# A change to a kernel

A Trainium2 kernel in raw Bass. Each change is traced through the code before it is run; then its result is given, and at the end why.

## The inputs

The reference program's inputs, by name, type and shape:

~~~text
x: float32 [16, 128, 256]
ctx_2048: float32 [16, 128, 256]
mask_BxSxS2_ff0: float32 [16, 128, 128]
g_xattn: float32 [4]
g_ffn: float32 [4]
L0_xattn_Wq: float32 [512, 256]
L0_xattn_Wk: float32 [256, 64]
L0_xattn_Wv: float32 [256, 64]
L0_xattn_Wsk: float32 [256, 64]
L0_xattn_Wsv: float32 [256, 64]
L0_xattn_Wo: float32 [256, 256]
L0_ffn_router_w: float32 [8, 256]
L0_ffn_w1: float32 [8, 256, 128]
L0_ffn_w2: float32 [8, 256, 128]
L0_ffn_w3: float32 [8, 128, 256]
L1_xattn_gamma: float32 []
L1_ffn_gate_w: float32 [8, 256]
L1_ffn_expert_w: float32 [8, 256, 256]
L1_ffn_expert_b: float32 [8, 256]
L2_xattn_wq: float32 [256, 256]
L2_xattn_bq: float32 [256]
L2_xattn_wk: float32 [256, 256]
L2_xattn_bk: float32 [256]
L2_xattn_wv: float32 [256, 256]
L2_xattn_bv: float32 [256]
L2_xattn_wo: float32 [256, 256]
L2_xattn_bo: float32 [256]
L2_ffn_factors: float32 [8, 256, 256]
L2_ffn_bias: float32 [256]
L3_ffn_w12: float32 [8, 256, 256]
L3_ffn_w3: float32 [8, 256, 128]
L3_ffn_router_w: float32 [8, 256]
L3_ffn_expert_bias: float32 [8]
L3_ffn_sw1: float32 [1024, 256]
L3_ffn_sw2: float32 [1024, 256]
L3_ffn_sw3: float32 [256, 1024]
~~~

## The kernel

This version passes the check below. Parts that the changes do not touch are left out, as marked.

~~~python
import numpy as np
from contextlib import ExitStack
import concourse.bass as bass
from concourse import mybir
F32 = mybir.dt.float32
BF16 = mybir.dt.bfloat16
F32R = mybir.dt.float32r
U32 = mybir.dt.uint32
I32 = mybir.dt.int32
ALU = mybir.AluOpType
ACT = mybir.ActivationFunctionType
AX = mybir.AxisListType
NB = 16
T = 128
C = 256
NC = C // 128
# ... lines 17 to 40 left out
    def __init__(self, sem, per, credit=0, base=0):
        self.sem, self.per, self.credit = sem, per, base + credit
        self.given = credit
    def at(self, item, k):
        return item * self.per + (k + self.credit)
def bass_program(nc, a, out, n_stages=8):
    ctx = ExitStack()
    with ctx:
# ... lines 49 to 55 left out
        def bank(n, k=1):
            return psum[:, 512 * n:512 * (n + k)]
# ... lines 58 to 66 left out
        x_done = Flag(sem("x_done"), 1)
# ... lines 68 to 93 left out
        ctxT = sb("ctxT", [128, 2, NC, T])
        q_f_at = here()
        q_f = sb("q_f", [128, 2, C])
        kv_f = sb("kv_f", [128, 2, 2, 128])
# ... lines 98 to 180 left out
        msk = q_f[:].rearrange("p s (w t) -> p s w t", w=2)
# ... lines 182 to 186 left out
        fsum = kv_f[:].rearrange("p s c k -> p (s c k)").rearrange("p (c n) -> p c n", c=NC)
# ... lines 188 to 191 left out
        def over(at, name, shape, dt=F32):
# ... lines 193 to 196 left out
        xnTh = over(q_f_at, "xnTh", [128, 2, NC, 2 * T], F32R)
# ... lines 198 to 281 left out
        xs = nc.dram_tensor("xs", (TOP_E * REGION + TOP_E * T, C), F32, kind="Internal").ap()
        ys = nc.dram_tensor("ys", (N_TILES * T, C), F32, kind="Internal").ap()
        eb_in, eb_out, eb_loaded = sem("eb_in"), sem("eb_out"), sem("eb_loaded")
        eb_split = Flag(sem("eb_split"), 5, 1)
        factors = PT[:, 2048:6144]
        fsum_ready = sem("fsum_ready")
        escr = nc.dram_tensor("escr", (3, TOP_E * C), BF16, kind="Internal").ap()
        kscr = nc.dram_tensor("kscr", (NB, 3, 128, C), BF16, kind="Internal").ap()
        qscr = nc.dram_tensor("qscr", (2, 3, 128, C), BF16, kind="Internal").ap()
        ends = {}
        w1_high, w1_low, w3_high, w3_low = sem("w1_high"), sem("w1_low"), sem("w3_high"), sem("w3_low")
        w_loaded = {k: sem(f"w_loaded{k}") for k in (1, 3, 4, 5)}
        prep_w = Flag(sem("prep_w"), 0)
        f = {}
        shared = {}
        def stage_flags(s, names, n_items=NB):
            for n, per, credit in names:
                count = NB // 2 if n[-1] in "01" else NB if (n, per, credit) in LN else n_items
                if (n, credit) not in shared:
                    shared[n, credit] = [sem(n + (f"_{credit}" if credit else "")), 0]
                entry = shared[n, credit]
                f[s, n] = Flag(entry[0], per, credit, entry[1])
                entry[1] += per * count
        given = set()
        def give(eng, keys):
            for key in keys:
                fl = f.get(key)
                if fl and fl.given and (key[1], fl.given) not in given:
                    given.add((key[1], fl.given))
                    eng.sem_inc(fl.sem, fl.given)
        LN = [("stats", 1, 0), ("mv", 1, 0), ("veps", 1, 0), ("rstd", 1, 0), ("xn", 1, 0)]
        stage_flags(0, [
            ("ctx_loaded0", 16, 0), ("ctx_loaded1", 16, 0),
            ("stats", 1, 0), ("mv", 1, 0), ("veps", 1, 0), ("rstd", 1, 0), ("xn", 1, 0), ("xnT_psum", 1, 0), ("xnT", 1, 0),
            ("qkv_psum", 1, 0), ("qkv", 2, 0), ("qparts", 4, 0), ("kparts", 4, 0), ("placed", len(VALUE_ROWS), 0),
            ("kT_psum", 1, 0), ("qT_psum", 2, 0), ("qkT", 3, 0),
            ("sq", 5, 0), ("mx", 5, 0), ("mparts", 4, 0), ("mxT_psum", 1, 0), ("mxT", 1, 0),
            ("st", 4, 0), ("p", 4, 0), ("pv", 1, 0), ("pvc", 1, 0), ("pvT", 1, 0), ("rden", 1, 0), ("on", 1, 0), ("oT_psum", 1, 0), ("oT", 1, 0), ("y", 1, 0)])
        UP_RING, DISTANCE = 4, 3
        def ff_flags(s):
            names = LN + [("xnT_psum", 1, 0), ("xnT", 1, 0), ("y", {3: 4, 5: 1, 7: 8}[s], 4 if s == 7 else 0),
                          ("acc", {3: 17, 5: 1, 7: 1}[s], {3: 8, 5: 2, 7: 2}[s])]
            if s == 5:
                names += [("bias", 4, 0)]
            else:
                names += [("lg_psum", 1, 0), ("lg", 1, 1), ("xnTh", 1, 0), ("xnTl", 1, 0)]
            if s == 3:
                names += [("route", 7, 0), ("tanh", 1, 0), ("mparts", 4, 0), ("mxT_psum", 1, 0), ("mxT", 1, 0), ("pv", 1, 0)]
            if s == 7:
                names += [(n, 8, 0) for n in ("hh", "hl", "up", "silu")] + [("h", 8, UP_RING)]
            stage_flags(s, names, NB // 2)
        STEPS_R = 13
        def per_tile(name, per=1):
            return Flag(sem(name), per)
        fr_stats, fr_mv, fr_rstd, fr_xn = per_tile("fr_stats"), per_tile("fr_mv"), per_tile("fr_rstd", 3), per_tile("fr_xn")
        fr_xT_psum, fr_xT, fr_lg_psum, fr_lg = per_tile("fr_xT_psum"), per_tile("fr_xT"), per_tile("fr_lg_psum"), per_tile("fr_lg")
        route = per_tile("fr_route", STEPS_R)
        th_ready, place_psum = per_tile("th_ready"), per_tile("place_psum")
        count_psum, table_ready, zeroed = sem("count_psum"), sem("table_ready"), sem("zeroed")
        scattered = [sem(f"scattered{k}") for k in range(4)]
        gathered = [sem(f"gathered{k}") for k in range(4)]
        combined, summed, weighed = per_tile("combined"), per_tile("summed"), per_tile("weighed", 2)
        xt_in = [sem(f"xt_in{k}") for k in range(8)]
        y_out = [sem(f"y_out{k}") for k in range(3)]
        R7 = Flag(route.sem, 18, 0, STEPS_R * (NB // 2))
        th7, place7 = Flag(th_ready.sem, 1, 0, NB // 2), Flag(place_psum.sem, 1, 0, NB // 2)
        r7_stats, r7_mv, r7_rstd, r7_xn = (Flag(fl.sem, n, 0, NB * fl.per) for fl, n in ((fr_stats, 2), (fr_mv, 2), (fr_rstd, 4), (fr_xn, 2)))
        r7_xT_psum, r7_xT, r7_lg_psum, r7_lg = (Flag(fl.sem, 1, 0, NB) for fl in (fr_xT_psum, fr_xT, fr_lg_psum, fr_lg))
        combined7, summed7 = Flag(combined.sem, 1, 0, NB), Flag(summed.sem, 1, 0, NB)
        tile_flags = ["xT_psum", "xT", "xTl", "up", "silu", "uh", "qT_psum", "hh", "hl", "pvT", "pvc"]
        stage_flags(1, [(n, 1, 0) for n in tile_flags], N_TILES)
        tile_flags7 = ["xT_psum", "xT", "qT_psum", "q_psum", "k_psum", "pvc", "pvT", "mxT_psum", "oT", "oT_psum", "on"]
        stage_flags(2, LN + [("parts", 4, 0), ("q_stored0", 16, 0), ("q_stored1", 16, 0), ("v_loaded0", 16, 0), ("v_loaded1", 16, 0), ("v", 1, 0),
                             ("sq", 4, 0), ("mx", 4, 0), ("mparts", 4, 0), ("mxT_psum", 1, 0), ("mxT", 2, 0), ("st", 4, 0), ("p", 4, 0),
                             ("pv", 1, 0), ("rden", 1, 0), ("on", 1, 0)])
        sel2_in = sem("sel2_in")
        k_in2, q_in2 = ([sem(f"{n}_in2_{u}") for u in range(3)] for n in "kq")
        ff_flags(3)
        stage_flags(4, LN + [("ctx_loaded0", 16, 0), ("ctx_loaded1", 16, 0), ("msk_loaded0", 32, 0), ("msk_loaded1", 32, 0), ("msk", 2, 0), ("quant", 6, 0), ("xT_psum", 1, 0), ("xT", 1, 0), ("q_psum", 1, 0), ("k_psum", 1, 0),
                             ("qdve", 3, 0), ("k", 2, 0), ("qT_psum", 1, 0), ("qT", 1, 0), ("sq", 1, 0), ("mx", 2, 0), ("mparts", 4, 0),
# ... lines 362 to 368 stand in the diff
            def __init__(self, st, base, names, weights, buffers):
                self.st, self.base = st, base
                (self.t_psum, self.t_high, self.t_low, self.u_psum, self.u_silu, self.u_h, self.h_psum, self.h_high, self.h_low,
                 self.d_psum, self.d_out) = (f[st, n] for n in names)
                self.wh, self.wl = weights
                self.xt, self.xTh, self.xTl, self.silt, self.ht, self.hTh, self.hTl, self.yt = buffers
            def loaded(self, j):
                return 16 * (j // 8 + 1 + (self.base and (N_TILES - j % 8 + 7) // 8))
            def stored(self, n):
                return 16 * (n + self.base * (N_TILES // 3))
        L1 = TileLoop(1, 0, tile_flags, (w1h, w1l), (xt, xTh, xTl, silt, ht, hTh1, hTl1, yt))
        L7 = TileLoop(8, 1, tile_flags7, (w7h, w7l), (xt7, xTh7, xTl7, silt7, ht7, hTh7, hTl7, yt7))
        ends[0] = (x_done.sem, NB)
        ends[1] = (L1.d_out.sem, L1.d_out.at(N_TILES, 0))
        for s in (3, 5, 7):
            fl = f[s, "acc"]
            ends[s] = (fl.sem, fl.at(NB // 2, 0))
        for n, s in enumerate((2, 4, 6)):
            ends[s] = (x_done.sem, NB * (n + 2))
        block = ctx.enter_context(nc.Block())
        def plain(eng):
            eng.sem_inc(waited, 1)
        def s0_sp_first(sp):
            for b in range(2):
                sp.dma_start(ctxT[:, b], a["ctxT"][:, b]).then_inc(f[0, f"ctx_loaded{b}"].sem, 16)
        def s0_sp(sp):
            F = lambda n: f[0, n]
            def load(b, s):
                sp.dma_start(ctxT[:, s], a["ctxT"][:, b]).then_inc(F(f"ctx_loaded{s}").sem, 16)
            def clear(q):
                if q > 0:
                    sp.wait_ge(zeroed, 16 * q)
                else:
                    sp.wait_ge(zero_ready, 2)
                if q < NB:
                    rows = xs[0:TOP_E * REGION].rearrange("(e q p) d -> q p e d", e=TOP_E, p=T)[q]
                else:
                    rows = xs[TOP_E * REGION:].rearrange("(e p) d -> p e d", p=T)
                sp.dma_start(rows, qpad[:, 0:8].rearrange("p h w -> p (h w)").unsqueeze(1).to_broadcast([T, TOP_E, C])).then_inc(zeroed, 16)
            def weights(k):
                m = 10240 // W13_PIECES
                sp.dma_start(arena[:, m * k:m * (k + 1)], a["w13"][:, m * k:m * (k + 1)]).then_inc(w_loaded[1], 16)
            for n in range(NB - 2):
                sp.wait_ge(F("qkv_psum").sem, F("qkv_psum").at(n, 1))
                load(n + 2, n % 2)
                if n >= 1:
                    clear(n - 1)
                if n % 3 == 2:
                    weights(n // 3)
            for q in range(NB - 3, NB + 1):
                clear(q)
        def front_stats(dve, t):
            sl = 2 + t % 2
            dve.wait_ge(x_done.sem, t + 1)
            if t >= 2:
                dve.wait_ge(fr_xn.sem, fr_xn.at(t - 2, 1))
            nc.vector.bn_stats(stats[:, sl], x[:, t]).then_inc(fr_stats.sem, 1)
            dve.wait_ge(fr_stats.sem, fr_stats.at(t, 1))
            nc.vector.bn_aggr(mv[:, sl], stats[:, sl]).then_inc(fr_mv.sem, 1)
        def front_rstd(pool, t):
            sl = 2 + t % 2
            P = nc.gpsimd
            pool.wait_ge(fr_mv.sem, fr_mv.at(t, 1))
            P.tensor_scalar(veps[:, sl], mv[:, sl, 1:2], EPS_LN, None, ALU.add).then_inc(fr_rstd.sem, 1)
            pool.wait_ge(fr_rstd.sem, fr_rstd.at(t, 1))
            P.tensor_tensor(rstd[:, sl], veps[:, sl], minus_half[:], ALU.pow).then_inc(fr_rstd.sem, 1)
            pool.wait_ge(fr_rstd.sem, fr_rstd.at(t, 2))
            P.tensor_scalar(nmr[:, t % 2], mv[:, sl, 0:1], rstd[:, sl], -1.0, ALU.mult, ALU.mult).then_inc(fr_rstd.sem, 1)
        def front_apply(act, t):
            sl = 2 + t % 2
            act.wait_ge(fr_rstd.sem, fr_rstd.at(t, 3))
            if t >= 4:
                act.wait_ge(scattered[t % 4], 32 * (t // 4))
            nc.scalar.activation(xn1[:, t % 4], x[:, t], ACT.Identity, scale=rstd[:, sl], bias=nmr[:, t % 2]).then_inc(fr_xn.sem, 1)
        def front_transpose(pe, t):
            pe.wait_ge(fr_xn.sem, fr_xn.at(t, 1))
            if t >= 1:
                pe.wait_ge(fr_lg.sem, fr_lg.at(t - 1, 1))
            if t >= 2:
                pe.wait_ge(route.sem, route.at(t // 2 - 1, 8))
# ... lines 449 to 679 left out
        def s0_dve(dve):
# ... lines 681 to 687 left out
            def q_view(s):
                return q_f[:, s].rearrange("p (h d) -> p h d", d=D0)
# ... lines 690 to 789 left out
        def s0_act(act):
# ... lines 791 to 800 left out
            def body(i, s, half_i):
# ... lines 802 to 838 left out
                if among(m):
                    wait("qkv_psum", m, 1)
                    A.activation(q_f[:, s], bank(0)[:, 128:384], ACT.Copy, scale=float(D0) ** -0.5).then_inc(F("qkv").sem, 1)
                    if among(b):
                        wait("placed", b, len(VALUE_ROWS))
                    A.copy(kv_f[:, s], bank(0).rearrange("p (c k) -> p c k", c=4)[:, 0:4:3, :]).then_inc(F("qkv").sem, 1)
            s0_turns(act, body)
        def s0_pe(pe):
# ... lines 847 to 859 left out
            def project(m, s, turn):
                wait(f"ctx_loaded{s}", turn, 16)
# ... lines 862 to 864 left out
                for c in range(NC):
                    t = MM(bank(0)[:, 0:384], ctxT[:, s, c], w0c[:, c], start=False, stop=(c == NC - 1), skip_group_check=True)
# ... lines 867 to 1006 left out
        def s0_pool(pool):
# ... lines 1008 to 1013 left out
            def k_split(n, s):
                kf = kv_f[:, s, :, 0:64].rearrange("p c (h d) -> p c h d", d=D0)
# ... lines 1016 to 1029 left out
            def place_values(b, s):
# ... lines 1031 to 1033 left out
                for k, (r0, c, blk, tiles) in enumerate(VALUE_ROWS):
                    if k:
                        wait("placed", b, k)
                    src = kv_f[32 * blk:32 * blk + 32, s, c, 64:128].rearrange("p (h d) -> p h d", d=D0)
# ... lines 1038 to 1157 left out
                nc.scalar.copy(xnTh[:, s], bank(0).rearrange("p (c t) -> p c t", c=NC)).then_inc(F("xnTh").sem, 1)
# ... lines 1159 to 1228 left out
            dve.wait_ge(F("xnTh").sem, F("xnTh").at(b, 1))
# ... lines 1230 to 1338 left out
            pe.wait_ge(F("xnTh").sem, F("xnTh").at(n, 1))
# ... lines 1340 to 1614 left out
        def tiles_sp(sp, L):
            def load(j):
                if j < N_TILES:
                    sl = j % 8
                    if j >= 8:
                        sp.wait_ge(L.t_psum.sem, L.t_psum.at(j - 8, 1))
                    row = sp.value_load(table[0:1, 0, j:j + 1], min_val=0, max_val=TOP_E * REGION + (TOP_E - 1) * T)
                    sp.dma_start(L.xt[:, sl], xs[bass.ds(row, T)]).then_inc(xt_in[sl], 16)
# ... lines 1623 to 1628 left out
            for j in range(6):
                load(j)
            if L.st == 1:
                sp.dma_start(wq_n, a["w4n"].rearrange("p (w o c) -> p w o c", w=2, o=2)).then_inc(w_loaded[4], 16)
            for j in range(N_TILES):
                load(j + 6)
# ... lines 1635 to 2164 left out
        def s4_sp(sp):
            F = lambda n: f[4, n]
            def load(b, s):
                sp.dma_start(ctxT[:, s], a["ctxT"][:, b]).then_inc(F(f"ctx_loaded{s}").sem, 16)
                sp.dma_start(msk[:, s, 0], a["mask"][:, b]).then_inc(F(f"msk_loaded{s}").sem, 16)
                sp.dma_start(msk[:, s, 1], a["maskT"][:, b]).then_inc(F(f"msk_loaded{s}").sem, 16)
            load(0, 0)
            load(1, 1)
            with sp.Fori(0, NB // 2 - 1) as i:
                for u in range(2):
# ... lines 2175 to 2177 left out
                    load(i * 2 + (u + 2), u)
# ... lines 2179 to 2376 left out
        def s4_pe(pe):
# ... lines 2378 to 2386 left out
            def project_values(b, s, turn):
                wait(f"ctx_loaded{s}", turn, 16)
                for c in range(2):
                    MM(bank(1)[:, C:2 * C], ctxT[:, s, c], wvT[:, c], start=(c == 0), stop=(c == 1))
            def project_keys(s):
                for g in range(2):
                    for c in range(2):
                        t = MM(bank(2)[:, 128 * g:128 * (g + 1)], wkT[:, c, g], ctxT[:, s, c], start=(c == 0), stop=(c == 1))
# ... lines 2395 to 2414 left out
                    plain(pe)
                for r in range(4):
                    wait("p", p, r // 2 + 1)
                    for g in range(4):
                        t = MM(bank(3)[32 * g:32 * (g + 1), 128 * r:128 * (r + 1)], v4[:, s, 4 * g + r], ptv[:, r, g],
                               start=(r == 0), stop=(r == 3), skip_group_check=True)
                t.then_inc(F("pv").sem, 1)
            def transpose_values(p):
                wait("pvc", p, 1)
                plain(pe)
                for r in range(4):
                    t = nc.tensor.transpose(bank(3)[:, 128 * r:128 * (r + 1)], bc_sb[:, 128 * r:128 * (r + 1)], ident[:])
                t.then_inc(F("pvT").sem, 1)
            def transpose_o(p):
                wait("oquant", p, 6)
                for c in range(2):
                    t = nc.tensor.transpose(bank(3).bitcast(BF16)[:, 512 + 128 * c:512 + 128 * (c + 1)], qo[:, 128 * c:128 * (c + 1)], identb[:])
                t.then_inc(F("oT_psum").sem, 1)
            def output(p):
                wait("oT", p, 1)
                for c in range(2):
                    t = MM(bank(3)[:, 0:C], qoT[:, c], qwT[:, 1, c], start=(c == 0), stop=(c == 1))
                t.then_inc(F("y").sem, 1)
            def first():
                transpose_x(0)
                project_values(0, 0, 0)
                project_keys(0)
                project(0)
                transpose_q(0)
            def body(pp, p, b, n, m, s, turn):
                if n is not None:
                    project_values(n, 1 - s, turn + s)
                wait("msk", b, 2)
                wait("p", b, -1)
                add_mask(s, 0, 0)
                if pp is not None:
                    transpose_o(pp)
                wait("p", b, 0)
                add_mask(s, 0, 1)
                if pp is not None:
                    output(pp)
                wait("k", b, 2)
                wait("qT", b, 1)
                for g in range(4):
                    for r in range(4):
                        t = MM(bank(4 + r)[:, 128 * g:128 * (g + 1)], qT4[32 * r:32 * r + 32, s, g], kT4[32 * r:32 * r + 32, s, g // 2], start=False, stop=True, skip_group_check=True)
                t.then_inc(F("sq").sem, 1)
                if p is not None:
                    values(p, 1 - s)
                if n is not None:
                    transpose_x(n)
                    project_keys(1 - s)
                    project(n)
                for k in range(2):
                    wait("mx", b, k + 1)
                    add_mask(s, 1, k)
                wait("mparts", b, 4)
                plain(pe)
                nc.tensor.transpose(bank(0).bitcast(BF16)[0:48, 0:128], mxp4[:].rearrange("p r h -> p (r h)"), identb[:]).then_inc(F("mxT_psum").sem, 1)
                if p is not None:
                    transpose_values(p)
                wait("mxT", b, 1)
                for r in range(4):
                    for g in range(4):
                        MM(bank(4 + r)[:, 128 * g:128 * (g + 1)], sel4[:, 4 * r + g], mxq4[:], start=False, stop=False, skip_group_check=True)
                if n is not None:
                    transpose_q(n)
                for g in range(4):
                    for r in range(4):
                        t = MM(bank(4 + r)[:, 128 * g:128 * (g + 1)], kT4[32 * r:32 * r + 32, s, g // 2], qT4[32 * r:32 * r + 32, s, g], start=False, stop=True, skip_group_check=True)
                t.then_inc(F("st").sem, 1)
            def last():
                if n_stages > 5:
                    ff_front_pe(5, pe, 0, 0)
                transpose_o(NB - 2)
                output(NB - 2)
                values(NB - 1, 1)
                transpose_values(NB - 1)
                transpose_o(NB - 1)
                output(NB - 1)
# ... lines 2495 to 2500 stand in the diff
            return f[6, RAW_SLOTS[b % 4]]
# ... lines 2502 to 2508 stand in the diff
                sp.dma_start(w7_raw[b % 4], a["w7"][:, b * W7C:(b + 1) * W7C]).then_inc(raw_in(b).sem, 16)
            for b in range(2):
                load(b)
                load_rows(b)
                load_w(b)
            sp.wait_ge(fsum_ready, 8)
            for b in range(2, 4):
# ... lines 2516 to 2529 stand in the diff
            def apply(b):
                ln_apply(6, dve, b, b % 2, xn[:, b % 2, 0])
            for b in range(2):
                ln_stats(6, dve, b, None, b)
            apply(0)
            ln_stats(6, dve, 2, None, 0)
            apply(1)
            for b in range(NB):
                if b < NB - 2:
                    dve.wait_ge(F("s_psum").sem, F("s_psum").at(b, 1))
                    apply(b + 2)
                if b < NB - 3:
                    ln_stats(6, dve, b + 3, None, (b + 3) % 2)
                if n_stages > 7 and b == NB - 2:
                    pair_apply(dve, 0)
                w = slice(b * W7C, (b + 1) * W7C)
                dve.wait_ge(F("w7_high").sem, F("w7_high").at(b, 1))
                nc.vector.tensor_tensor(w7l[:, w], w7_raw[b % 4], w7h[:, w].bitcast(F32), ALU.subtract).then_inc(F("w7_low").sem, 1)
                dve.wait_ge(F("y").sem, F("y").at(b, 1))
                nc.vector.scalar_tensor_tensor(x[:, b], bank(4 + b % 2)[:, 0:C], gates[:, 3:4], x[:, b], ALU.mult, ALU.add).then_inc(x_done.sem, 1)
                if n_stages > 7 and b == NB - 3:
                    dve.wait_ge(x_done.sem, 3 * NB + 2)
                    pair_stats(dve, 0)
        def s6_act(act):
            F = lambda n: f[6, n]
            for b in range(NB):
                act.wait_ge(F("s_psum").sem, F("s_psum").at(b, 1))
                nc.scalar.activation(sgm[:, b % 2], bank(2 + b % 2).rearrange("p (n m) -> p n m", n=2), ACT.Sigmoid, scale=float(T) ** -0.5).then_inc(F("s").sem, 1)
                act.wait_ge(raw_in(b).sem, raw_in(b).at(b // 4, 16))
                nc.scalar.copy(w7h[:, b * W7C:(b + 1) * W7C], w7_raw[b % 4]).then_inc(F("w7_high").sem, 1)
        def s6_pe(pe):
            F = lambda n: f[6, n]
            MM = nc.tensor.matmul
            def scores(b):
                pe.wait_ge(F("xn").sem, F("xn").at(b, 1))
                pe.wait_ge(rows_in(b).sem, rows_in(b).at(b // 4, 16))
                for n in range(2):
                    t = MM(bank(2 + b % 2)[:, C * n:C * (n + 1)], xn[:, b % 2, 0, 128 * n:128 * (n + 1)], ctx_rows[b % 4], start=True, stop=True)
                t.then_inc(F("s_psum").sem, 1)
            scores(0)
            for b in range(NB):
                if b + 1 < NB:
# ... lines 2572 to 2582 stand in the diff
        c_in = [sem("c_in0"), sem("c_in1")]
        c_parts = Flag(sem("c_parts"), 4)
        c_out = [sem("c_out0"), sem("c_out1")]
        def ctx_split(pool, fetch):
            def one(b, u, turn):
                first = isinstance(b, int) and b < 2
                last = isinstance(b, int) and b >= NB - 2
                pool.wait_ge(c_in[u], turn * 16 + 16)
                plain(pool)
                if not first:
                    pool.wait_ge(c_out[u], turn * 16)
                split3(nc.gpsimd, pool, cnat[:, u], lambda n: cparts[:, u, n], cres[:], c_parts, b)
                pool.wait_ge(c_parts.sem, c_parts.at(b, 4))
                pool.dma_start(kscr[b].rearrange("r p n -> p r n"), cparts[:, u]).then_inc(c_out[u], 16)
                if not last:
                    fetch(b + 2, u)
            return one
        @block.sync
        def _(sp):
            sp.dma_start(x[:, 0:2], a["x"][:, 0:2]).then_inc(loaded_x[0], 16)
            for t, name in ((w0x, "w0x"), (w0c, "w0c")):
                sp.dma_start(t, a[name]).then_inc(loaded_c, 16)
            s0_sp_first(sp)
            sp.wait_ge(loaded_c, LOADS_0)
            sp.dma_start(ext0[:, 0:2400], a["ext0"].bitcast(BF16)).then_inc(loaded_s0, 16)
            sp.dma_start(w0o, a["w0o"]).then_inc(loaded_s0, 16)
            sp.dma_start(x[:, 2:NB], a["x"][:, 2:NB]).then_inc(loaded_x[1], 16)
            sp.dma_start(tri[:], a["tri"].bitcast(BF16)).then_inc(loaded_route, 16)
            for t, name in ((steer, "steer"), (wr, "wr"), (iota8, "iota8")):
                sp.dma_start(t[:], a[name]).then_inc(loaded_route, 16)
            for t, name in ((sbias, "sbias"), (bkc, "bkc"), (fb, "fb")):
                sp.dma_start(t[:], a[name]).then_inc(loaded_later, 16)
            sp.dma_start(rows4[:, 0:3], a["rows4"]).then_inc(loaded_later, 16)
            sp.dma_start(eb_n[:], a["eb"]).then_inc(eb_in, 16)
            s0_sp(sp)
            if n_stages > 1:
                tiles_sp(sp, L1)
            if n_stages > 2:
                s2_sp(sp)
                sp.dma_start(wkT, a["wkT"]).then_inc(w_loaded[3], 16)
                sp.dma_start(wvT, a["wvT"]).then_inc(w_loaded[3], 16)
                sp.dma_start(sel4, a["sel4"].bitcast(BF16)).then_inc(w_loaded[3], 16)
            if n_stages > 3:
                stage_over(sp, 3)
                sp.dma_start(factors, a["w5"]).then_inc(w_loaded[5], 16)
            if n_stages > 4:
                stage_over(sp, 4)
                s4_sp(sp)
                stage_over(sp, 5)
            if n_stages > 6:
                s6_sp(sp)
            if n_stages > 7:
                tiles_sp(sp, L7)
            done = sem("stored")
            for q in range(4):
                if n_stages == 8:
                    sp.wait_ge(f[7, "acc"].sem, f[7, "acc"].at(2 * q + 2, 0))
                    sp.wait_ge(combined7.sem, combined7.at(4 * q + 3, 1))
                else:
                    sp.wait_ge(*ends[n_stages - 1])
                sp.dma_start(out[:, 4 * q:4 * q + 4], x[:, 4 * q:4 * q + 4]).then_inc(done, 16)
            sp.wait_ge(done, 64)
        @block.scalar
        def _(act):
            for t, name in ((ident, "ident"), (gates, "gates")):
                act.dma_start(t[:], a[name]).then_inc(loaded_c, 16)
            for t, name in ((q_const, "q_const"), (k_const, "k_const"), (ohq0, "ohq0")):
                act.dma_start(t[:], a[name].bitcast(BF16)).then_inc(loaded_c, 16)
            act.dma_start(mxp0[:].rearrange("p q e r -> p (q e r)"), a["mxp0"].bitcast(BF16)).then_inc(loaded_c, 16)
            act.wait_ge(loaded_c, LOADS_0)
            A = nc.scalar
            A.activation(gates[:, 0:8], gates[:, 0:8], ACT.Tanh).then_inc(gates_ready, 1)
            for s in range(2):
                A.copy(q_parts[:, s, :, 48:64], q_const[:].rearrange("p (h r) -> p h r", h=H0))
                A.copy(k_parts[:, s, :, :, 48:64], k_const[:].rearrange("p (c h r) -> p c h r", c=2, h=HK0)).then_inc(gates_ready, 1)
            give(act, [(4, "p")])
            s0_act(act)
            for s, prog in enumerate((None, lambda: tiles_act(act, L1), lambda: s2_act(act), lambda: s3_act(act), lambda: s4_act(act),
                                      lambda: s5_act(act), lambda: s6_act(act), lambda: s7_act(act))):
                if 0 < s < n_stages:
# ... lines 2663 to 2767 left out
        def _(pe):
# ... lines 2769 to 2772 left out
            for s, prog in enumerate((None, lambda: tiles_pe(pe, L1), lambda: (s4_weights_pe(pe) if n_stages > 4 else None, s2_pe(pe)), lambda: s3_pe(pe), lambda: s4_pe(pe),
                                      lambda: s5_pe(pe), lambda: s6_pe(pe), lambda: s7_pe(pe))):
                if 0 < s < n_stages:
# ... lines 2776 to 2789 left out
                    if s == 7:
                        pe.wait_ge(f[6, "w7_low"].sem, NB)
# ... lines 2792 to 2796 left out
def layouts(inp):
# ... lines 2798 to 2806 left out
    d["ctxT"] = np.ascontiguousarray(inp["ctx_2048"].reshape(NB, T, NC, 128).transpose(3, 0, 2, 1))
# ... lines 2808 to 2896 left out
~~~

## The check

Each version is built for the chip and then run in the instruction-level simulator with its race detector on. The run must end, and the outputs must be finite and agree with the reference within bounds. A version can fail by a data race, a semaphore race, a deadlock, NaN or inf, wrong values, a read of memory that it has not written, or a refusal by the build. The simulator fills memory that was never written with NaN and refuses most reads of bytes that still belong to an earlier tile.

## Change 1, to the kernel above

~~~diff
--- before.py
+++ after.py
@@ -362,7 +362,7 @@
                              ("mxT_psum", 1, 0), ("mxT", 1, 0), ("st", 1, 0), ("p", 2, 2), ("pv", 1, 0), ("pvc", 1, 0), ("pvT", 1, 0), ("rden", 1, 0), ("on", 1, 0),
                              ("oquant", 6, 0), ("oT_psum", 1, 0), ("oT", 1, 0), ("y", 1, 0), ("fin", 2, 0)])
         ff_flags(5)
-        stage_flags(6, LN + [("w7_raw0", 16, 0), ("w7_raw1", 16, 0), ("msk_loaded0", 16, 0), ("msk_loaded1", 16, 0), ("q_stored0", 16, 0), ("q_stored1", 16, 0), ("w7_high", 1, 0), ("w7_low", 1, 0), ("ctx_loaded0", 16, 0), ("ctx_loaded1", 16, 0), ("rows_loaded0", 16, 0), ("rows_loaded1", 16, 0), ("s_psum", 1, 0), ("s", 1, 0), ("y", 1, 0)])
+        stage_flags(6, LN + [("w7_raw0", 16, 0), ("w7_raw1", 16, 0), ("msk_loaded0", 16, 0), ("msk_loaded1", 16, 0), ("q_stored0", 16, 0), ("q_stored1", 16, 0), ("w7_high", 1, 0), ("w7_low", 1, 0), ("ctx_loaded0", 16, 0), ("ctx_loaded1", 16, 0), ("v_loaded0", 16, 0), ("v_loaded1", 16, 0), ("rows_loaded0", 16, 0), ("rows_loaded1", 16, 0), ("s_psum", 1, 0), ("s", 1, 0), ("y", 1, 0)])
         ff_flags(7)
         stage_flags(8, [(n, 1, 0) for n in tile_flags7], N_TILES)
         class TileLoop:
@@ -2495,6 +2495,10 @@
             turns(pe, first, body, last)
         RAW_SLOTS = ("w7_raw0", "w7_raw1", "msk_loaded0", "msk_loaded1")
         ROW_SLOTS = ("rows_loaded0", "rows_loaded1", "q_stored0", "q_stored1")
+        COL_SLOTS = ("ctx_loaded0", "ctx_loaded1", "v_loaded0", "v_loaded1")
+        ctx_cols = [ctxT[:, 0], ctxT[:, 1]] + [kv_f[:, u] for u in range(2)]
+        def cols_in(b):
+            return f[6, COL_SLOTS[b % 4]]
         def rows_in(b):
             return f[6, ROW_SLOTS[b % 4]]
         def raw_in(b):
@@ -2502,7 +2506,7 @@
         def s6_sp(sp):
             F = lambda n: f[6, n]
             def load(b):
-                sp.dma_start(ctxT[:, b % 2], a["ctxT"][:, b]).then_inc(F(f"ctx_loaded{b % 2}").sem, 16)
+                sp.dma_start(ctx_cols[b % 4], a["ctxT"][:, b]).then_inc(cols_in(b).sem, 16)
             def load_rows(b):
                 sp.dma_start(ctx_rows[b % 4], a["ctx"][:, b]).then_inc(rows_in(b).sem, 16)
             def load_w(b):
@@ -2516,14 +2520,15 @@
                 load_rows(b)
                 load_w(b)
             stage_over(sp, 6)
-            for b in range(NB - 2):
-                if b < NB - 4:
-                    sp.wait_ge(F("s_psum").sem, F("s_psum").at(b, 1))
-                    load_rows(b + 4)
-                    sp.wait_ge(F("w7_low").sem, F("w7_low").at(b, 1))
-                    load_w(b + 4)
+            for b in range(2, 4):
+                load(b)
+            for b in range(NB - 4):
+                sp.wait_ge(F("s_psum").sem, F("s_psum").at(b, 1))
+                load_rows(b + 4)
+                sp.wait_ge(F("w7_low").sem, F("w7_low").at(b, 1))
+                load_w(b + 4)
                 sp.wait_ge(F("y").sem, F("y").at(b, 1))
-                load(b + 2)
+                load(b + 4)
         sgm = PT[:, 5120:6144].rearrange("p (s n m) -> p s n m", s=2, n=2)
         def s6_dve(dve):
             F = lambda n: f[6, n]
@@ -2572,11 +2577,11 @@
                     scores(b + 1)
                 elif n_stages > 7:
                     pair_transpose(pe, 0)
-                pe.wait_ge(F(f"ctx_loaded{b % 2}").sem, F(f"ctx_loaded{b % 2}").at(b // 2, 16))
+                pe.wait_ge(cols_in(b).sem, cols_in(b).at(b // 4, 16))
                 pe.wait_ge(F("s").sem, F("s").at(b, 1))
                 pe.wait_ge(x_done.sem, b + (3 * NB - 1))
                 for n in range(2):
-                    t = MM(bank(4 + b % 2)[:, 0:C], ctxT[:, b % 2, n], sgm[:, b % 2, n], start=(n == 0), stop=(n == 1))
+                    t = MM(bank(4 + b % 2)[:, 0:C], ctx_cols[b % 4][:, n], sgm[:, b % 2, n], start=(n == 0), stop=(n == 1))
                 t.then_inc(F("y").sem, 1)
             if n_stages > 7:
                 pair_logits(pe, 0)
~~~

### Trace

1. The diff in order.
- `stage_flags(6, ...)` gains `v_loaded0` and `v_loaded1`, each with 16 per item and no credit.
- New `COL_SLOTS`, `ctx_cols` and `cols_in(b)`: four column buffers, `ctxT[:, 0]`, `ctxT[:, 1]`, `kv_f[:, 0]`, `kv_f[:, 1]`, with one semaphore each.
- `load(b)` in `s6_sp` now targets `ctx_cols[b % 4]` and increments `cols_in(b)`.
- After `stage_over(sp, 6)` it adds loads 2 and 3. The loop shrinks from 14 to 12 trips, and each trip ends with `load(b + 4)` instead of `load(b + 2)`.
- `s6_pe` waits on `cols_in(b).at(b // 4, 16)` and uses `ctx_cols[b % 4][:, n]` as the stationary operand, into banks 4 and 5 as before.

2. Shapes. `ctxT` is `[128, 2, NC, T]` with NC = 2 and T = 128, so one slot is [128, 2, 128]. `kv_f` is `[128, 2, 2, 128]`, so `kv_f[:, u]` is also [128, 2, 128]. Both come from `sb(...)` with no dtype argument, so they share the default. The source `a["ctxT"][:, b]` is [128, NC, T] by `layouts`. The operand `[:, n]` is [128, 128] with unit inner step in all four slots, so the matmul form is the same. All destinations are SBUF, and all span 128 partitions.

3. Semaphore bases. In `stage_flags` a name ending in 0 or 1 advances its entry by per * 8.
- `ctx_loaded0/1` appear in stages 0 and 4, so the stage 6 base is 256. Stage 0 makes one load per slot in `s0_sp_first`, then 14 more over the two slots, hence 8 each, and 8 * 16 = 128. Stage 4 makes two loads first, then 7 trips of two, again 8 each. The base is real.
- `v_loaded0/1` appear before only in stage 2, so the base is 128. That needs eight DMA increments per slot in `s2_sp`, whose lines are left out. The declared per is 16 and NB = 16 items over two slots gives 8, which agrees; the body itself is unseen.
- Stage 4's list, stage 0's list and `ff_flags` have no `v_loaded` name, so no other declared item raises it.

4. Values in stage 6. Batch 0 waits `ctx_loaded0` ≥ 256 + 16 = 272. Batch 4 uses the same slot with 288, batch 8 with 304, batch 12 with 320. Batch 2 waits `v_loaded0` ≥ 144, batch 14 waits 128 + 3 * 16 + 16 = 192. Each semaphore receives four increments of 16 and four waits, for batches b, b + 4, b + 8, b + 12. The old alternation with 8 items per slot is gone from both sides.

5. Can two DMAs on one slot semaphore be in flight together? Completion of a DMA is not ordered by its queue, and the Trainium skill's DMA page says that two transfers sharing a semaphore can fill each other's count. Here `load(b + 4)` follows `sp.wait_ge(F("y").sem, F("y").at(b, 1))`, and `y` for b is incremented by a matmul issued after PE passed the full count for b. So the load for b has landed before the next increment on its semaphore is issued. The last stage 2 increments on `v_loaded` must have been consumed by its readers before stage 2's output ends; `stage_over` lies far past that.

6. Slot reuse. For b = 0, SP waits `y(0)`, then writes batch 4 into `ctxT[:, 0]`, which PE has finished. For b = 6 it writes batch 10 into `kv_f[:, 0]` after `y(6)`. For b = 11 it writes batch 15 into `kv_f[:, 1]` after `y(11)`. `y` is attached to the second matmul of the pair, and matmuls complete in program order, so both reads of the stationary operand are finished.

7. Coverage. Loads 0 and 1 come from the first loop, 2 and 3 from the new one, and 4 to 15 from b = 0 to 11. Every batch is loaded once. `load_rows(b + 4)` and `load_w(b + 4)` still run for b = 0 to 11, with the same `s_psum` and `w7_low` waits. The removed waits are `y(12)` and `y(13)`, which guarded only the loads of 14 and 15 into the two-slot ring; these now sit behind `y(10)` and `y(11)` in a four-slot ring.

8. Deadlock. PE at batch 4 needs `load(4)`, which needs `y(0)`, `s_psum(0)` and `w7_low(0)`. DVE reaches `w7_low(0)` after `apply(2)`, which needs `s_psum(0)`, and after `w7_high(0)` from ACT. ACT needs `s_psum(0)` and raw load 0. None needs a batch 4 item. At b = 11 the same chain requires the loads of items up to 11, issued by trip 7, and for `scores(12)` the rows of batch 12, issued at trip 8. No cycle appears.

9. What else lives in `kv_f`? `fsum` is a view of the whole of it. The first new write, `load(2)`, is after both `sp.wait_ge(fsum_ready, 8)` and `stage_over(sp, 6)`. Is `fsum` still read after that? `ends[5]` is `acc.at(8, 0)`, that is, all eight pair updates of stage 5. `factors` is loaded as `a["w5"]`, so `fsum` belongs to stage 5, and its readers feed those updates. The reading lines are left out. Placing `load(2)` before `stage_over` would have met them; it is not there.

10. What about `msk`? It views `q_f`, not `kv_f`, and belongs to stage 4. Stage 0's writes by `A.copy(kv_f[:, s], ...)` and the Pool reads are long over.

11. `xnTh` is the serious neighbour. It starts at `q_f_at` and is 2 * 2 * 256 * 4 = 4096 bytes. `q_f` takes 2 * 256 * 4 = 2048 bytes and `kv_f` 2 * 2 * 128 * 4 = 2048. So `xnTh[:, 0]` is exactly `q_f` and `xnTh[:, 1]` exactly `kv_f`. Stage 7 begins inside stage 6: at b = 15 PE runs `pair_transpose(pe, 0)` before the final column matmuls. ACT may then write `xnTh` for pair 0 while PE still reads `kv_f[:, 1]` for batch 15.

12. With slot 0 for pair 0, that write lands in `q_f` only, bytes 0 to 2047. Batches 14 and 15 are in bytes 2048 to 4095. No overlap.

13. Pair 1 writes `xnTh[:, 1]`. The copy takes its input from `bank(0)`, filled by PE transposes for pair 1. The only pair work in the printed `s6_pe` is pair 0, so pair 1's transposes follow the batch 15 matmuls on PE, and the `xnT_psum` increment orders ACT behind them. That closes the overlap.

14. The placement of `ctx_rows`, `w7_raw` and `xnTl` is in lines left out. Whether one of them shares `kv_f` cannot be read. `xnTh` and `fsum` are the visible aliases, and both close.

15. Forecast: the version should pass. The riskiest new access is the DMA into `kv_f`, ordered after `fsum` by `stage_over(sp, 6)` and before `xnTh[:, 1]` by PE order with the `xnT_psum` handoff. The residual risk is an unseen alias or an unseen `v_loaded` count; either would most likely show as a race or a hang.

Verdict before the run: it passes the check (chance of passing: 80 in 100).

### Result

The version passed the check. It also gave the right result on a Trainium2 chip.

## Why change 1 passed

A near version failed with a data race:

~~~text
RaceCondition: Single-core race (core 0)
WRITE(xnTh_51) without proper synchronization with prior op READ(q_f) which is PE instruction #7555, but this WRITE is only synchronized with PE instructions through #7554.
Prior Instruction I-20223 :  PE Matmult wait:S[x_done]>=62 out=[dt.float32@psum_set+2560:[[4096, 128], [1, 256]]] in=[dt.float32@PT_set+5632:[[6144, 128], [1, 256]], dt.float32@q_f_set+256:[[512, 128], [1, 128]]] start_tensor_calc=True stop_tensor_calc=False tile_size=(128, 128) tile_position=(0, 0) 
Current Instruction I-3286 : ACT TensorCopy out=[dt.float32r@xnTh_51_set:[[1024, 128], [1, 512]]] in=[dt.float32@psum_set:[[4096, 128], [1, 512]]]  update:S[xnTh]++1
~~~

From that version to this one:

~~~diff
--- before.py
+++ after.py
@@ -2497,5 +2497,5 @@
         ROW_SLOTS = ("rows_loaded0", "rows_loaded1", "q_stored0", "q_stored1")
         COL_SLOTS = ("ctx_loaded0", "ctx_loaded1", "v_loaded0", "v_loaded1")
-        ctx_cols = [ctxT[:, 0], ctxT[:, 1]] + [q_f[:, u].rearrange("p (c t) -> p c t", c=NC) for u in range(2)]
+        ctx_cols = [ctxT[:, 0], ctxT[:, 1]] + [kv_f[:, u] for u in range(2)]
         def cols_in(b):
             return f[6, COL_SLOTS[b % 4]]
@@ -2518,8 +2518,9 @@
             sp.wait_ge(fsum_ready, 8)
             for b in range(2, 4):
-                load(b)
                 load_rows(b)
                 load_w(b)
             stage_over(sp, 6)
+            for b in range(2, 4):
+                load(b)
             for b in range(NB - 4):
                 sp.wait_ge(F("s_psum").sem, F("s_psum").at(b, 1))
~~~

The riskiest point is the start of stage 7 inside stage 6. At b = 15 PE issues `pair_transpose(pe, 0)` before the last two column matmuls. ACT's `nc.scalar.copy(xnTh[:, s], bank(0)...)` for pair 0 can therefore follow the transposes while PE still reads the column buffer of batch 15.

`xnTh` is laid at `q_f_at`. One slot is 2 * 256 * 4 = 2048 bytes, as large as `q_f`; `kv_f` takes the next 2048. `ctx_cols = [ctxT[:, 0], ctxT[:, 1]] + [kv_f[:, u] for u in range(2)]` keeps batches 14 and 15 out of `xnTh[:, 0]`.

The near version used `q_f[:, u]`. Its message names a matmul with `S[x_done]>=62`, which is b = 15 since b + 47 = 62. It reads `q_f_set+256`, that is `q_f[:, 1]`, against an ACT write of 512 elements from the start of `xnTh`. PE was ordered only through #7554, and the read was #7555.

`kv_f` is also `fsum`, so loads 2 and 3 moved behind `stage_over(sp, 6)`. Leaving them before it was not run with `kv_f`.

The deciding rule is the code's aliasing together with the message's ordering: a handoff from earlier PE work does not cover a later PE read.

The trace in hindsight. The forecast was right. Steps 11 and 12 decided it: they found that pair 0's copy may run beside batch 15's matmuls, and that slot 0 of `xnTh` ends where `kv_f` begins. The near version's message confirms that hazard for `q_f`. Step 3's count of `v_loaded` increments, step 9's readers of `fsum`, and step 13's order for pair 1 rested on left-out lines. Step 14's unseen aliases did as well. The passing run found no race or hang from any of them. Step 9's remark that an earlier `load(2)` "would have met them" remains not run.

To carry over. When a prefetch ring borrows a buffer that a later stage overlays, compute which slot of the overlay covers it, and check whether that stage's early first item can write it before the ring's last read.
